# A change to a kernel

A Trainium2 kernel in raw Bass. Each change is traced through the code before it is run; then its result is given, and at the end why.

## The inputs

From the reference program:

~~~python
kernel_name = 'mk_cond_seq_d4_seqx_r4_a5e1bf'
~~~

The reference program's inputs, by name, type and shape:

~~~text
x: float32 [8, 512, 256]
cond_256: float32 [8, 64]
L0_cond_norm_w: float32 [256, 64]
L0_cond_up_w: float32 [2048, 256]
L0_cond_down_w: float32 [256, 1024]
L1_cond_Wd: float32 [128, 256]
L1_cond_bd: float32 [128]
L1_cond_Wu: float32 [256, 128]
L1_cond_bu: float32 [256]
L1_cond_Wdd: float32 [32768, 64]
L1_cond_bdd: float32 [32768]
L1_cond_Wdu: float32 [32768, 64]
L1_cond_bdu: float32 [32768]
L2_cond_attn_gamma_w: float32 [256, 64]
L2_cond_attn_beta_w: float32 [256, 64]
L2_cond_W_q: float32 [256, 256]
L2_cond_W_k: float32 [256, 256]
L2_cond_W_v: float32 [256, 256]
L2_cond_W_o: float32 [256, 256]
L2_cond_attn_alpha_w: float32 [256, 64]
L2_cond_ffn_gamma_w: float32 [256, 64]
L2_cond_ffn_beta_w: float32 [256, 64]
L2_cond_gate_w: float32 [1024, 256]
L2_cond_hidden_w: float32 [1024, 256]
L2_cond_out_w: float32 [256, 1024]
L2_cond_out_b: float32 [256]
L2_cond_ffn_alpha_w: float32 [256, 64]
L3_cond_weight: float32 [256]
L3_cond_bias: float32 [256]
L3_cond_lin_w: float32 [256, 64]
L3_cond_lin_b: float32 [256]
~~~

## The kernel

This version passes the check below. Parts that the changes do not touch are left out, as marked.

~~~python
from contextlib import ExitStack
import concourse.bass as bass
from concourse import mybir
F32 = mybir.dt.float32
F32R = mybir.dt.float32r
BF16 = mybir.dt.bfloat16
ACT = mybir.ActivationFunctionType
ALU = mybir.AluOpType
AX = mybir.AxisListType.X
P = 128
NB, L, D = 8, 512, 256
KD = D // P
C = 64
FF = 1024
KF = FF // P
BN = 128
NH, DH = 16, 16
GH = 4
NG = NH // GH
KT = L // P
NT = NB * KT
# ... lines 22 to 27 left out
LEAD = 7
BLK = 32
MAGIC = 12582912.0
NCHUNK = NB
# ... lines 32 to 45 left out
def build(nc, x, xT, condT, cond_w, vec, up_wT, down_wT, gen_w, gen_base, gen_bias,
          wqT, wkT, wvT, woT, gate_wT, hid_wT, out_wT, outT):
    ctx = ExitStack()
    with ctx:
# ... lines 50 to 58 left out
        xres = sb(ctx, "xres", [P, NB, KD, L])
        gen = sb(ctx, "gen", [P, NB, 512])
        cv = sb(ctx, "cv", [P, 8, KD, NB])
        vecs = sb(ctx, "vecs", [P, 6, KD])
# ... lines 63 to 85 left out
def all_stages(nc, ctx, sb, pb, sem, x, xT, condT, cond_w, vec, up_wT, down_wT,
# ... lines 87 to 89 left out
    with ctx:
        cond_diag = sb(ctx, "cond_diag", [P, 2, NB])
# ... lines 92 to 96 left out
        rms = sb(ctx, "rms", [P, NT])
        r0 = sb(ctx, "r0", [P, NT])
# ... lines 99 to 107 left out
        mx = [sb(ctx, f"mx{i}", [P, BLK]) for i in range(2)]
# ... lines 109 to 112 left out
        first = -(-nc.sbuf_base // 32) * 32
# ... lines 114 to 126 left out
        chunk = [at(f"chunk{i}", [P, 8, L]) for i in range(2)]
# ... lines 128 to 131 left out
        condw = at("condw", [C, 8, D])
# ... lines 133 to 141 left out
        vtmp = at("vtmp", [P, KT, D])
        w_hi["o"] = at("wo_hi", [P, KD, D], F32R)
        w_lo["o"] = at("wo_lo", [P, KD, D], F32R)
        hf = at("hf", [P, KD, L])
        m_hi = at("m_hi", [P, KD, L], F32R)
        m_lo = at("m_lo", [P, KD, L], F32R)
        tmp = at("tmp", [P, L])
# ... lines 149 to 156 left out
        xtok = shared[:].rearrange("p (b t d) -> p b t d", b=NB, t=KT)
# ... lines 158 to 160 left out
        up_lo = at("up_lo", [P, KD, 2 * FF], F32R)
# ... lines 162 to 217 left out
        fgate_ps = [mx_ps[:, n] for n in range(2)]
        wide_ps = [mx_ps, st_ps[0]]
# ... lines 220 to 226 stand in the diff
        S = {n: sem(ctx, "b_" + n) for n in (
            "wv av_zeroed minus vaug_ones raw_hi raw_lo setup "
            "x1_hi x1_lo g_hi g_lo l1d_ps dn_f dn_hi dn_lo l1u_ps x2 sqa addA suma_ps lna rn "
            "t h h_hi h_lo qk_ps qk_hi qk_lo qk0_out qk1_out v_ps vtmp vaug "
            "mx_zeroed mx_ready mx_free mT m_hi m_lo max_out "
            "st_ready exp av_step oaug oden0_out oden1_out opk0_in opk1_in dens_in lnd rcp rec_out den_in on on_hi on_lo op_ps x3 "
            "sqf addF sumf_ps lnf rf").split()}
        ring = [sem(ctx, f"b_ring{g}_loaded") for g in range(NG)]
        mrow = [sem(ctx, f"b_mrow{g}_loaded") for g in range(NG)]
# ... lines 236 to 244 left out
        def flags(j):
            return (j, 0 <= j + 1 < NB, 0 <= j < NB, 0 <= j - 1 < NB, 0 <= j - 2 < NB)
        def opening(step):
            order = [(j, i) for j in (-1, 0) for i in range(NH)]
            taken = [0]
            def upto(j, i):
                while taken[0] < len(order) and order[taken[0]] <= (j, i):
                    step(*flags(order[taken[0]][0]), order[taken[0]][1])
                    taken[0] += 1
# ... lines 254 to 263 left out
        def wait(eng, name, count):
            if not (isinstance(count, int) and count <= 0):
                eng.wait_ge(S[name], count)
# ... lines 267 to 274 left out
        def x_of(b, k):
            return one(xres, b)[:, :, k].rearrange("p a t -> p (a t)")
        def x_all(b):
            return one(xres, b).rearrange("p a k t -> p (a k) t")
# ... lines 279 to 286 stand in the diff
        def groups_of(heads):
            return [(mb, h // GH) for mb, h in heads if h % GH == GH - 1]
        def normalise_heads(engine, eng, f):
            wait(eng, "den_in", 32 * (f + 1))
            for par in range(2):
                eng.wait_ge(S[f"opk{par}_in"], 128 * (f + 1))
            engine.tensor_tensor(opk[:], opk[:], hf[:], ALU.mult).then_inc(S["on"], 1)
# ... lines 294 to 314 left out
        def piece(n, half):
            raw = raw_w[n][:].rearrange("p (k n) -> p k n", k=KF if n == 2 else KD)
            if n == 2:
                rows = slice(half * KF // 2, (half + 1) * KF // 2)
                return raw[:, rows], out_hi[half][:], out_lo[:, rows]
            c = slice(half * FF // 2, (half + 1) * FF // 2)
            hi, lo = ((gate_hi, gate_lo), (hid_hi, hid_lo))[n]
            return raw[:, :, c], hi[:, :, c], lo[:, :, c]
# ... lines 323 to 346 stand in the diff
                if cc == 4:
                    sp.wait_ge(A["x1"], 2 * KT)
# ... lines 349 to 351 left out
            for half in range(2):
                sp.dma_start(gen[:, :, half * 256:(half + 1) * 256],
                             gen_dram[half].rearrange("b p n -> p b n")).then_inc(A["gen_loaded"], 16)
            def load_ring(b, g):
                if isinstance(b, int) and b == 0:
                    sp.wait_ge(A["val_done"], NT if g else NT - KT)
                else:
                    wait_apart(sp, "st_ready", 2 * (NH * (b - 1) + GH * (g + 1)), (S["raw_lo"], 3))
                sp.wait_ge(S[f"qk{g * 2 // NG}_out"], 16 * 2 * STORES * (b + 1))
                for dram, dst in ((qo_dram, qring), (ko_dram, kring)):
                    heads = dram[bass.ds(b, 1), g * GH:(g + 1) * GH, :, :].rearrange(
                        "a (c s) r q -> s (a r) c q", s=2)
                    for s in range(2):
                        sp.dma_start(dst[g][s * HALF:s * HALF + QROWS].bitcast(F32), heads[s]).then_inc(ring[g], 16)
# ... lines 366 to 396 left out
            def spread_sums(f, p):
                if p is not None:
                    wait_apart(sp, "v_ps", 2 * (p + 1), (S["raw_lo"], 3))
# ... lines 400 to 422 left out
            def step(j, has_a, has_p, has_b, has_f, i):
                b, p, f = j - 1, j, j - 2
                if i == 0 and has_b:
                    load_ring(b, 3)
                if i == 0 and has_f:
                    store_heads(f, 2)
                if i in (1, 5, 9) and has_b:
                    store_max(b, (i + 3) // 4)
                if i in (2, 6, 10) and has_b:
                    load_max(b, (i + 2) // 4)
                opens = isinstance(j, int) and j == 0
                if i == 5 and opens:
                    load_ring(p, 0)
                if 2 <= i < 6 and has_p:
                    store_parts(p, i - 2)
                if i == 3 and has_f:
                    store_heads(f, 3)
                if i == 4 and has_f:
                    gather_sums(f)
                if i == 6 and has_f:
                    store_reciprocals(f)
                if i == 7 and has_p and not opens:
                    load_ring(p, 0)
                if i == 7 and has_f:
                    spread_sums(f, p if has_p else None)
                if i == 7 and has_p:
                    load_ring(p, 1)
                    if opens:
                        key_units()
                if i == 10 and has_b:
                    store_heads(b, 0)
                if i == 11 and has_p:
                    load_ring(p, 2)
                if i == 11 and has_b:
                    store_heads(b, 1)
                if i == 13 and has_p:
                    store_max(p, 0)
                if i == 14 and has_p:
                    load_max(p, 0)
            def load_ffn_weights(n):
                if n == 0:
                    wait(sp, "v_ps", 2 * NB)
# ... lines 465 to 478 left out
            for b, par, makes, ends in batches(sp):
                if ends:
                    sp.wait_ge(F["fin"], KD * b)
                    sp.dma_start(outT[bass.ds(b - 1, 1)].rearrange("a (k p) t -> p (a k) t", p=P), x_all(b - 1)) \
                        .then_inc(F["stored"], 16)
            for hh, cs in halves:
                sp.wait_ge(F["fin"], KD * (NB + hh))
                sp.dma_start(outT[NB - 1].rearrange("(k p) t -> p k t", p=P)[:, :, cs], xres[:, NB - 1, :, cs]) \
                    .then_inc(F["stored"], 16)
# ... lines 488 to 494 stand in the diff
            nc.gpsimd.memset(eps5[:], 1e-5).then_inc(A["consts"], 1)
# ... lines 496 to 512 left out
            def step(j, has_a, has_p, has_b, has_f, i):
                a, p, b, f = j + 1, j, j - 1, j - 2
                if i == 0 and has_p:
                    for k in range(KD):
                        wait(pool, "h_hi", KD * p + k + 1)
                        sub(m_lo[:, k], hf[:, k], m_hi[:, k].bitcast(F32)).then_inc(S["h_lo"], 1)
                if isinstance(j, int) and j == 1 and i == 0:
                    pool.wait_ge(S["vaug_ones"], 1)
                if i < KT and has_b:
                    wait(pool, "vtmp", 2 * b + i // 2 + 1)
                    wait_apart(pool, "av_step", 4 * (NG * b - 1) + i + 1, (S["mx_zeroed"], 2))
                    nc.gpsimd.tensor_copy(vaug[:, i, :, 0:DH], vtmp[:, i].rearrange("p (h d) -> p h d", d=DH)) \
                        .then_inc(S["vaug"], 1)
                if i == 1 and has_a:
                    wait(pool, "g_hi", a + 1)
                    sub(g_lo[:], one(gen, a).rearrange("p a n -> p (a n)"), g_hi[:].bitcast(F32)) \
                        .then_inc(S["g_lo"], 1)
                if i == 5 and has_a:
                    wait(pool, "x1_hi", a + 1)
                    sub(m_lo[:], x_all(a), m_hi[:].bitcast(F32)).then_inc(S["x1_lo"], 1)
# ... lines 533 to 539 stand in the diff
                if i == 10 and has_f:
                    low_heads(nc.gpsimd, pool, f)
                if i == 12 and has_a:
                    wait(pool, "sqa", a + 1)
                    nc.gpsimd.tensor_tensor(tmp[:], hf[:, 0], hf[:, 1], ALU.add).then_inc(S["addA"], 1)
                if i == 14 and has_f:
                    wait(pool, "sqf", f + 1)
                    if has_a:
                        wait(pool, "suma_ps", a + 1)
                    nc.gpsimd.tensor_tensor(tmp[:], hf[:, 0], hf[:, 1], ALU.add).then_inc(S["addF"], 1)
                for mb, g in groups_of(heads_of(j, i, has_p, has_b)):
                    split_max(NG * mb + g, mb, g)
                if i == NH - 1 and has_a:
                    wait_apart(pool, "rn", a + 1, (S["mx_zeroed"], 2))
                    if has_f:
                        wait_apart(pool, "addF", f + 1, (S["mx_zeroed"], 2))
                    for k in range(KD):
                        nc.gpsimd.tensor_tensor(hf[:, k], x_of(a, k), rn[:], ALU.mult).then_inc(S["t"], 1)
            for n, w in enumerate("qko"):
                wait(pool, "raw_hi", n + 1)
                sub(w_lo[w][:].rearrange("p k n -> p (k n)"), shared[:, n * 512:(n + 1) * 512],
                    w_hi[w][:].rearrange("p k n -> p (k n)").bitcast(F32)).then_inc(S["raw_lo"], 1)
            opening(step)(0, NH - 1)
            pool.wait_ge(A["down"], NT)
            nc.gpsimd.memset(vaug[:], 1.0).then_inc(S["vaug_ones"], 1)
            for turn in iterations(pool):
                for i in range(NH):
                    step(*turn, i)
            for i in range(NH):
# ... lines 569 to 580 stand in the diff
            def up_high(n):
                act.wait_ge(A[f"up{n}_loaded"], 16)
                nc.scalar.activation(up_hi[:, :, up_cols(n)], up_raw[:, :, up_cols(n)], ACT.Copy) \
                    .then_inc(A["up_hi"], 1)
            def squares(n0, n1):
                for n in range(n0, n1):
                    if n:
                        act.wait_ge(A["sq_chain"], n)
                    nc.scalar.activation(sq[:], xtok[:, n // KT, n % KT], ACT.Square,
                                         accum_out=ssq[:, n:n + 1]).then_inc(A["sq_chain"], 1)
            def roots(n0, n1):
                act.wait_ge(A["sq_chain"], n1)
                act.wait_ge(A["consts"], 4)
                nc.scalar.activation(rms[:, n0:n1], ssq[:, n0:n1], ACT.Sqrt,
                                     bias=eps6[:], scale=1.0 / D).then_inc(A["r0sq"], 1)
            act.wait_ge(A["consts"], 2)
# ... lines 597 to 611 stand in the diff
                act.wait_ge(A["cv"], 2)
                for k in range(KD):
                    nc.scalar.activation(tb[:, k], cv[:, C_LIN, k], ACT.Tanh, bias=vecs[:, V_LB, k:k + 1]) \
                        .then_inc(A["cvx"], 1)
# ... lines 616 to 658 left out
            def step(j, has_a, has_p, has_b, has_f, i):
# ... lines 660 to 676 left out
                if i == 5 and has_a:
                    wait(act, "qk_ps", 4 * a)
                    copy(m_hi[:], x_all(a)).then_inc(S["x1_hi"], 1)
                if i in (6, 7) and has_p:
                    u = i - 6
                    wait(act, "v_ps", 2 * p + u + 1)
                    wait(act, "vaug", KT * p)
                    copy(vtmp[:, 2 * u:2 * u + 2].rearrange("p t n -> p (t n)"), misc[:]).then_inc(S["vtmp"], 1)
                if i == 8 and has_a:
# ... lines 686 to 691 left out
                    copy(dn_hi, tmp[:]).then_inc(S["dn_hi"], 1)
# ... lines 693 to 701 left out
                if has_b:
# ... lines 703 to 708 left out
                    for half in range(2):
                        wait(act, "st_ready", 2 * h + half + 1)
# ... lines 711 to 719 left out
                if i == 0 and has_p:
                    for k in range(KD):
                        wait(act, "h", KD * p + k + 1)
                        copy(m_hi[:, k], hf[:, k]).then_inc(S["h_hi"], 1)
                if i == 1 and has_a:
                    act.wait_ge(A["gend"], a + 1 if isinstance(a, int) else NB)
# ... lines 726 to 728 left out
                    root(rn[:], a + 1, "lna", "rn")
                if i == 11 and has_a:
                    if has_f:
                        wait(act, "on", f + 1)
                    wait_apart(act, "x2", KD * (a + 1), (S["raw_hi"], 3))
                    nc.scalar.activation(hf[:], x_all(a), ACT.Square).then_inc(S["sqa"], 1)
                if i == 13 + behind(j) and has_f:
                    wait(act, "x3", KD * (f + 1))
                    if has_a:
                        wait(act, "addA", a + 1)
                    nc.scalar.activation(hf[:], x_all(f), ACT.Square).then_inc(S["sqf"], 1)
# ... lines 740 to 743 left out
            upto = opening(step)
            for i in range(NB // 2):
                first, last = i == 0, i == NB // 2 - 1
                for c in range(2):
                    for t in range(KT):
                        n = 8 * i + 4 * c + t
                        u = 4 * c + t
                        if n in (29, 30, 31):
                            upto(0, n - 26)
                        if not first or u >= 2:
                            evac_qT(n - 2)
# ... lines 755 to 778 stand in the diff
                            high_weights("o")
                            nc.scalar.activation(wv[:].rearrange("p k n -> p (k n)"), raw[:, 3 * KD * D:4 * KD * D],
                                                 ACT.Copy).then_inc(S["wv"], 1)
                        if n in ACT_PLAN:
# ... lines 783 to 794 stand in the diff
            for b, par, makes, ends in batches(act):
                for f in range(KF):
# ... lines 797 to 810 left out
                    if f == 4 and ends:
                        wait_ffn(act, "d", b)
                        nc.scalar.activation(fsq, d, ACT.Square).then_inc(F["sq"], 1)
# ... lines 814 to 835 left out
            for hh, cs in halves:
                wait_ffn(act, "d", NB + hh)
                nc.scalar.activation(fsq[:, :, cs], d[:, :, cs], ACT.Square).then_inc(F["sq"], 1)
# ... lines 839 to 849 left out
        def _(dve):
            def scaled_x(b):
                if isinstance(b, int):
                    if b < 2:
                        dve.wait_ge(A[f"xT{b}_loaded"], 16)
                    else:
                        dve.wait_ge(A["xT_loaded"], 16 * (NB - 2))
# ... lines 857 to 864 left out
            def low_x(b, par):
                dve.wait_ge(A["xs_hi"], b + 1)
                if not (isinstance(b, int) and b < 2):
                    dve.wait_ge(A["val_done"], 4 * (b - 1))
# ... lines 869 to 885 stand in the diff
            nc.vector.tensor_reduce(wabs[:], down_raw, AX, ALU.add, apply_absolute_value=True) \
                .then_inc(A["down_abs"], 1)
            dve.wait_ge(A["wsum"], 1)
            nc.vector.tensor_scalar(wmean[:], gen_ps[:, 256:257], 1.0 / (D * FF), 1e-5, ALU.mult, ALU.max) \
                .then_inc(A["wq_chain"], 1)
            dve.wait_ge(A["wq_chain"], 1)
            nc.vector.reciprocal(wrec[:], wmean[:]).then_inc(A["wq_chain"], 1)
            nc.vector.tensor_scalar(wdq[:], wmean[:], 1.0 / 127.0, None, ALU.mult).then_inc(A["wq_chain"], 1)
            def quantise_down():
                dve.wait_ge(A["wq_chain"], 3)
                nc.vector.tensor_scalar(down_raw, down_raw, wrec[:], MAGIC, ALU.mult, ALU.add) \
                    .then_inc(A["wq_chain"], 1)
                dve.wait_ge(A["wq_chain"], 4)
                nc.vector.tensor_scalar(down_raw, down_raw, MAGIC, -1.0, ALU.subtract, ALU.max) \
                    .then_inc(A["wq_chain"], 1)
                dve.wait_ge(A["wq_chain"], 5)
                nc.vector.tensor_scalar(dq[:].rearrange("p k n -> p (k n)"), down_raw, 1.0, None, ALU.min) \
                    .then_inc(A["down_q"], 1)
            def later_constants():
                dve.wait_ge(A["base_loaded"], 32)
                nc.vector.scalar_tensor_tensor(out=base[:], in0=bias[:], scalar=0.1, in1=base[:],
                                               op0=ALU.mult, op1=ALU.add).then_inc(A["basev"], 1)
# ... lines 908 to 910 left out
                for k in range(KD):
                    nc.vector.tensor_scalar(c3[:, k], tb[:, k], vecs[:, V_B, k:k + 1], vecs[:, V_W, k:k + 1],
                                            ALU.add, ALU.mult).then_inc(A["c3"], 1)
# ... lines 914 to 917 left out
            def residual(n, b, t):
# ... lines 919 to 921 left out
                nc.vector.scalar_tensor_tensor(
                    out=x1[:], in0=y_ps[:, 0:D], scalar=deq[:, t:t + 1],
                    in1=xtok[:, bass.ds(b, 1), t].rearrange("p a d -> p (a d)"),
                    op0=ALU.mult, op1=ALU.add).then_inc(A["x1"], 1)
            def generated(b):
                if b == 0:
                    dve.wait_ge(A["gen_loaded"], 32)
                nc.vector.scalar_tensor_tensor(out=gen[:, b], in0=gen[:, b], scalar=0.1, in1=base[:],
                                               op0=ALU.mult, op1=ALU.add).then_inc(A["gend"], 1)
            def turn_max(G, g):
                wait(dve, "mx_free", 16 * (G + 1))
                wait(dve, "m_lo", G)
                wait(dve, "mT", G)
                nc.vector.transpose(mT[:], mx[g % 2][:]).then_inc(S["mT"], 1)
            def step(j, has_a, has_p, has_b, has_f, i):
                a, p, b, f = j + 1, j, j - 1, j - 2
                heads = heads_of(j, i, has_p, has_b)
                maxima = [(mb, h, qt) for mb, h in heads for qt in range(KT)]
                def take_maxima(some):
                    for mb, h, qt in some:
                        n = KT * (NH * mb + h) + qt
                        col = (h % 2 * (GH // 2) + h % GH // 2) * KT + qt
                        wait(dve, "mx_ready", n + 1)
                        nc.vector.tensor_reduce(mx[h // GH % 2][:, col:col + 1], mx_ps[:, qt % 2], AX,
                                                ALU.max).then_inc(S["mx_free"], 1)
                early = 1 if i in (1, 2, 10) else 2
                take_maxima(maxima[:early])
                if 2 <= i < 6 and has_p:
                    m = i - 2
                    wait(dve, "qk_hi", 4 * p + m + 1)
                    nc.vector.tensor_tensor(stage[m % 2][:, 1], misc[:], stage[m % 2][:, 0].bitcast(F32),
                                            ALU.subtract).then_inc(S["qk_lo"], 1)
                if i in (10, 11) and has_a:
                    k = i - 10
                    wait(dve, "l1u_ps", KD * a + k + 1)
                    nc.vector.scalar_tensor_tensor(out=x_of(a, k), in0=misc[:],
                                                   scalar=vecs[:, V_BU, k:k + 1], in1=x_of(a, k),
                                                   op0=ALU.add, op1=ALU.add).then_inc(S["x2"], 1)
                if i - behind(j) in (12, 13) and has_f:
                    k = i - behind(j) - 12
                    wait(dve, "op_ps", KD * f + k + 1)
                    nc.vector.scalar_tensor_tensor(out=x_of(f, k), in0=misc[:],
                                                   scalar=cv[:, C_AA, k, bass.ds(f, 1)], in1=x_of(f, k),
                                                   op0=ALU.mult, op1=ALU.add).then_inc(S["x3"], 1)
                take_maxima(maxima[early:])
                for mb, g in groups_of(heads):
                    turn_max(NG * mb + g, g)
# ... lines 969 to 976 stand in the diff
            for i in range(NB // 2):
                first, last = i == 0, i == NB // 2 - 1
                for c in range(2):
                    for t in range(KT):
                        u = 4 * c + t
                        n = 8 * i + u
                        if not first or u >= 2:
                            m = u - 2
                            residual(n - 2, (2 * i + m // KT) if m >= 0 else 2 * i - 1, m % KT)
                        if n in DVE_PLAN:
# ... lines 987 to 993 stand in the diff
                        dve.wait_ge(A["h"], n + 1)
                        nc.vector.tensor_reduce(amax[:], h[:], AX, ALU.max, apply_absolute_value=True) \
# ... lines 996 to 999 left out
                        nc.vector.reciprocal(arc[:], amax[:]).then_inc(A["qchain"], 1)
# ... lines 1001 to 1011 left out
                        if first and u == 0:
                            quantise_down()
                        if first and u == 2:
# ... lines 1015 to 1021 stand in the diff
                            low_x(2 * i + c + 1, 1 - c)
# ... lines 1023 to 1034 stand in the diff
                if stage == 0:
                    wait(dve, "rf", b + 1)
                    for k in range(KD):
                        nc.vector.scalar_tensor_tensor(out=tn[:, k], in0=x_of(b, k),
                                                       scalar=cv[:, C_GF, k, bass.ds(b, 1)],
                                                       in1=gen[:, bass.ds(b, 1)].rearrange("p a n -> p (a n)"),
                                                       op0=ALU.mult, op1=ALU.mult).then_inc(F["t"], 1)
                if stage == 1:
                    for k in range(KD):
                        wait_ffn(dve, "t", KD * b + k + 1)
                        nc.vector.tensor_scalar(ffn_hi[par][:, k], tn[:, k], cv[:, C_BF, k, bass.ds(b, 1)], None,
                                                ALU.add).then_inc(F["h"], 1)
                if stage == 2:
                    for k in range(KD):
                        wait_ffn(dve, "h", 2 * KD * b + k + 1)
                        nc.vector.scalar_tensor_tensor(out=ffn_lo[par][:, k], in0=tn[:, k],
                                                       scalar=cv[:, C_BF, k, bass.ds(b, 1)],
                                                       in1=ffn_hi[par][:, k].bitcast(F32),
                                                       op0=ALU.add, op1=ALU.subtract).then_inc(F["h"], 1)
            def split_weights(n):
                src, hi, lo = piece(*PIECES[n])
                if n < 4:
                    wait(dve, "st_ready", 2 * (NH * (NB - 1) + GH * 2))
                else:
                    wait(dve, "st_ready", 2 * NH * NB)
# ... lines 1060 to 1063 left out
            for turn in iterations(dve):
                for i in range(NH):
                    step(*turn, i)
                    if isinstance(turn[0], int) and turn[0] == NB:
                        if 9 <= i < 13:
                            split_weights(i - 9)
                        if i == 13:
                            wait(dve, "st_ready", 2 * (NH * (NB - 1) + GH * 3))
# ... lines 1072 to 1077 left out
            for b, par, makes, ends in batches(dve):
                for f in range(KF):
# ... lines 1080 to 1109 left out
                    if f == 3 and ends:
                        wait_ffn(dve, "stat", 2 * b - 1)
                        nc.vector.tensor_tensor(d, x_all(b - 1), both(av_ps[:]), ALU.subtract).then_inc(F["d"], 1)
                    if f == 4 and ends:
                        wait_ffn(dve, "sq", b)
                        nc.vector.tensor_tensor(xsum, fsq[:, 0], fsq[:, 1], ALU.add).then_inc(F["added"], 1)
# ... lines 1116 to 1136 left out
            for hh, cs in halves:
                wait_ffn(dve, "sq", NB + hh)
                nc.vector.tensor_tensor(xsum[:, cs], fsq[:, 0, cs], fsq[:, 1, cs], ALU.add).then_inc(F["added"], 1)
# ... lines 1140 to 1143 left out
        def _(pe):
            def cond_products(m0, m1):
                for m in range(m0, m1):
                    for k in range(KD):
                        o = (m * KD + k) * NB
                        ins = nc.tensor.matmul(gen_ps[:, o:o + NB], condw[:, m, k * P:(k + 1) * P],
# ... lines 1150 to 1167 stand in the diff
                        pe.wait_ge(A["up_lo"], split + half)
                    o = col + half * 512
                    steps = [(k, a, w) for k in range(KD)
                             for a, w in hi_lo_passes((xs_hi[par], xs_lo[par]), (up_hi, up_lo))]
# ... lines 1172 to 1196 left out
                ins.then_inc(A["x1T_ps"], 1)
            def generate(cc, r, c):
# ... lines 1199 to 1205 stand in the diff
                    ins = nc.tensor.matmul(gen_ps[32 * ct:32 * ct + 2 * NB, :],
                                           cond_diag[:].rearrange("p a b -> p (a b)"), chunk[c][:, 4 * r + ct],
# ... lines 1208 to 1222 left out
            def mean_square(f):
                take_misc("lnf", f + 1)
                wait(pe, "addF", f + 1)
                nc.tensor.matmul(misc[:], mean_w[:], tmp[:], start=True, stop=True).then_inc(S["sumf_ps"], 1)
            def max_scores(mb, h, qt, wide=False):
                n = KT * (NH * mb + h) + qt
                r = h % 2 * HALF
                if wide:
                    wait(pe, "mx_free", KT * (h - 1) + qt // 2 * 2 + 2)
                    out = wide_ps[qt // 2][:, qt % 2]
                else:
                    wait(pe, "mx_free", n - 1)
# ... lines 1235 to 1238 left out
            def step(j, has_a, has_p, has_b, has_f, i):
# ... lines 1240 to 1244 left out
                if isinstance(j, int) and (j, i) == (-1, 7):
                    pe.wait_ge(A["gen"], ROUNDS * NCHUNK)
                if isinstance(j, int) and (j, i) == (0, 1):
                    wait(pe, "raw_lo", 3)
                    pe.wait_ge(S["wv"], 1)
# ... lines 1250 to 1256 stand in the diff
                for mb, h in heads:
                    mg = h // GH
                    if h % GH == 0:
                        pe.wait_ge(ring[mg], 64 * (mb + 1))
# ... lines 1261 to 1276 left out
                for half in range(2):
                    if has_b:
                        wait(pe, "exp", 2 * (NH * b + i) + half - 1)
# ... lines 1280 to 1306 left out
                if i in (5, 6) and has_p:
# ... lines 1308 to 1313 left out
                    ins.then_inc(S["v_ps"], 1)
# ... lines 1315 to 1333 left out
                if i == 13 and has_a:
                    take_misc("lna", a + 1)
                    wait(pe, "addA", a + 1)
                    nc.tensor.matmul(misc[:], mean_w[:], tmp[:], start=True, stop=True).then_inc(S["suma_ps"], 1)
                if i == 14 and has_f and not behind(j):
                    mean_square(f)
            upto = opening(step)
            free[:] = []
            for i in range(NB // 2):
                first = i == 0
                for c in range(2):
                    for t in range(KT):
# ... lines 1346 to 1349 left out
                        if not first or u:
                            pe.wait_ge(A["gelu"], n)
# ... lines 1352 to 1358 stand in the diff
                        if (n, "gate") in PE_PLAN:
                            upto(*PE_PLAN[n, "gate"])
                        if not first or u:
# ... lines 1362 to 1372 stand in the diff
                        if (n, "val") in PE_PLAN:
                            upto(*PE_PLAN[n, "val"])
            def first_maxima(h):
                if h == 0:
                    pe.wait_ge(A["gelu"], NT)
                    pe.wait_ge(ring[0], 64)
                for qt in range(KT):
# ... lines 1380 to 1399 stand in the diff
            def ffn_product(out, stat, mov, ks, first=True, last=True):
                steps = [(k, s, m) for k in ks for s, m in hi_lo_passes(stat, mov)]
                for n, (k, s, m) in enumerate(steps):
                    ins = nc.tensor.matmul(out, s(k), m(k), start=first and n == 0, stop=last and n == len(steps) - 1)
                return ins
            def gate(b, f, rows):
                n = KF * b + f
                if isinstance(b, int) and n == 0:
                    wait(pe, "mx_free", ALL_SCORES)
# ... lines 1409 to 1420 left out
            wait(pe, "exp", 2 * NH * NB)
# ... lines 1422 to 1471 left out
def kernel(**inputs):
# ... lines 1473 to 1480 left out
    vec = np.stack([bd, fm(a["L1_cond_bu"]), fm(a["L2_cond_out_b"]), fm(a["L3_cond_weight"]),
                    fm(a["L3_cond_bias"]), fm(a["L3_cond_lin_b"])], axis=1)
    cond_w = np.stack([t(a[n]) for n in (
# ... lines 1484 to 1487 left out
    gen_w = np.concatenate([down, up]).reshape(P, NCHUNK, 8, L).transpose(1, 0, 2, 3)
# ... lines 1489 to 1508 left out
~~~

## The check

Each version is built for the chip and then run in the instruction-level simulator with its race detector on. The run must end, and the outputs must be finite and agree with the reference within bounds. A version can fail by a data race, a semaphore race, a deadlock, NaN or inf, wrong values, a read of memory that it has not written, or a refusal by the build. The simulator fills memory that was never written with NaN and refuses most reads of bytes that still belong to an earlier tile.

## Change 1, to the kernel above

~~~diff
--- before.py
+++ after.py
@@ -220,7 +220,7 @@
         fhid_ps = [st_ps[n][:, 0] for n in range(2)]
         fout_ps = [st_ps[n][:, 1] for n in range(2)]
         A = {n: sem(ctx, "a_" + n) for n in (
-            "up0_loaded up1_loaded up2_loaded up3_loaded down_loaded norm_loaded small_loaded cond_zeroed cond_loaded xT0_loaded xT1_loaded x0_loaded xT_loaded x_loaded "
+            "up0_loaded up1_loaded up2_loaded up3_loaded xb1_loaded down_loaded norm_loaded small_loaded cond_zeroed cond_loaded xT0_loaded xT1_loaded x0_loaded xT_loaded x_loaded "
             "chunk0_loaded chunk1_loaded base_loaded consts up_hi up_lo down_abs wsum wq_chain down_q "
             "cond_ps cv cvx c3 sq_chain ssq r0sq r0 xs_f xs_hi xs gate_done gelu val_done h qchain q "
             "qT_ps qT down x1 x1T_ps x1T gen_zeroed gen_ps gen gen0_stored gen1_stored gen_loaded gend basev").split()}
@@ -279,8 +279,8 @@
         def heads_of(j, i, has_p, has_b):
             if isinstance(j, int) and j == 0:
                 return []
-            if isinstance(j, int) and j == 1 and GH + 2 * i < LEAD + i:
-                return [(0, GH + 2 * i), (0, GH + 2 * i + 1)]
+            if isinstance(j, int) and (j, i) == (1, 0):
+                return [(0, LEAD - 1), (0, LEAD)]
             if i + LEAD < NH:
                 return [(j - 1, i + LEAD)] if has_b else []
             return [(j, i + LEAD - NH)] if has_p else []
@@ -323,24 +323,38 @@
         ending = flags(NB + 1)
         @block.sync
         def _(sp):
-            sp.dma_start(xres[:, 0], xT[0].rearrange("(k p) t -> p k t", p=P)).then_inc(A["xT0_loaded"], 16)
-            for n in range(4):
+            def load_up(n):
                 c = up_cols(n)
                 sp.dma_start(up_raw[:, :, c], up_wT[:, c].rearrange("(k p) n -> p k n", p=P)) \
                     .then_inc(A[f"up{n}_loaded"], 16)
-            sp.dma_start(xtok[:, 0], x[0].rearrange("(t p) d -> p t d", p=P)).then_inc(A["x0_loaded"], 16)
+            def load_xT(b):
+                sp.dma_start(xres[:, b], xT[b].rearrange("(k p) t -> p k t", p=P)) \
+                    .then_inc(A[f"xT{b}_loaded" if b < 2 else "xT_loaded"], 16)
+            def load_x(b):
+                sp.dma_start(xtok[:, b], x[b].rearrange("(t p) d -> p t d", p=P)) \
+                    .then_inc(A[("x0_loaded", "xb1_loaded")[b] if b < 2 else "x_loaded"], 16)
+            sp.dma_start(cond_diag[0:C, 0, :], condT).then_inc(A["cond_loaded"], 16)
+            sp.dma_start(condw[:, 0], cond_w[0]).then_inc(A["norm_loaded"], 16)
+            load_xT(0)
+            load_up(0)
+            load_up(1)
+            load_x(0)
+            load_up(2)
+            load_up(3)
             sp.dma_start(down_raw.rearrange("p (k n) -> p k n", k=KF),
                          down_wT.rearrange("(k p) n -> p k n", p=P)).then_inc(A["down_loaded"], 16)
-            for b in range(1, NB):
-                sp.dma_start(xres[:, b], xT[b].rearrange("(k p) t -> p k t", p=P)) \
-                    .then_inc(A["xT1_loaded" if b == 1 else "xT_loaded"], 16)
-                sp.dma_start(xtok[:, b], x[b].rearrange("(t p) d -> p t d", p=P)).then_inc(A["x_loaded"], 16)
+            load_xT(1)
+            load_x(1)
+            sp.wait_ge(A["up_lo"], 4)
+            sp.dma_start(chunk[0][:], gen_w[0]).then_inc(A["chunk0_loaded"], 16)
             sp.dma_start(base[:], gen_base).then_inc(A["base_loaded"], 16)
             sp.dma_start(bias[:], gen_bias).then_inc(A["base_loaded"], 16)
-            sp.wait_ge(A["up_lo"], 4)
-            sp.dma_start(chunk[0][:], gen_w[0]).then_inc(A["chunk0_loaded"], 16)
+            for b in range(2, NB):
+                load_xT(b)
             sp.wait_ge(A["down_q"], 1)
             sp.dma_start(chunk[1][:], gen_w[1]).then_inc(A["chunk1_loaded"], 16)
+            for b in range(2, NB):
+                load_x(b)
             for cc in range(2, NCHUNK):
                 sp.wait_ge(A["gen_ps"], ROUNDS * (cc - 1))
                 sp.dma_start(chunk[cc % 2][:], gen_w[cc]).then_inc(A[f"chunk{cc % 2}_loaded"], 16)
@@ -488,7 +502,6 @@
             sp.wait_ge(F["stored"], 16 * (NB + 1))
         @block.gpsimd
         def _(pool):
-            nc.gpsimd.memset(cond_diag[:], 0.0).then_inc(A["cond_zeroed"], 1)
             nc.gpsimd.memset(ones[:], 1.0).then_inc(A["consts"], 1)
             nc.gpsimd.memset(mean_w[:], 1.0 / D).then_inc(A["consts"], 1)
             nc.gpsimd.memset(eps6[:], 1e-6).then_inc(A["consts"], 1)
@@ -533,7 +546,7 @@
                 if i == 8 and has_a:
                     wait(pool, "dn_hi", a + 1)
                     sub(dn_lo, tmp[:], dn_hi.bitcast(F32)).then_inc(S["dn_lo"], 1)
-                if isinstance(j, int) and j == 0 and i == 9:
+                if isinstance(j, int) and j == 0 and i == 13:
                     split_max(0, 0, 0)
                 if i == 9 and has_f:
                     normalise_heads(nc.gpsimd, pool, f)
@@ -569,12 +582,6 @@
                 step(*ending, i)
         @block.scalar
         def _(act):
-            act.dma_start(condw[:, 0], cond_w[0]).then_inc(A["norm_loaded"], 16)
-            act.wait_ge(A["cond_zeroed"], 1)
-            act.dma_start(cond_diag[0:C, 0, :], condT).then_inc(A["cond_loaded"], 16)
-            act.dma_start(cond_diag[C:2 * C, 1, :], condT).then_inc(A["cond_loaded"], 16)
-            act.dma_start(vecs[:], vec).then_inc(A["small_loaded"], 16)
-            act.dma_start(condw[:, 1:8], cond_w[1:8].rearrange("m c d -> c m d")).then_inc(A["small_loaded"], 16)
             def copy_cond(m0, m1):
                 nc.scalar.activation(cv[:, m0:m1].rearrange("p m k b -> p (m k b)"),
                                      gen_ps[:, m0 * KD * NB:m1 * KD * NB], ACT.Copy).then_inc(A["cv"], 1)
@@ -597,15 +604,18 @@
             nc.scalar.activation(mean_r[:], mean_w[:], ACT.Copy)
             act.wait_ge(A["cond_ps"], 1)
             copy_cond(0, 1)
-            up_high(0)
             act.wait_ge(A["xs_f"], 1)
             nc.scalar.activation(xs_hi[0][:], xs_f[:], ACT.Copy).then_inc(A["xs_hi"], 1)
+            up_high(0)
             up_high(1)
             act.wait_ge(A["x0_loaded"], 16)
             squares(0, KT)
             roots(0, KT)
             up_high(2)
             up_high(3)
+            act.dma_start(condw[:, 1:8], cond_w[1:8].rearrange("m c d -> c m d")).then_inc(A["small_loaded"], 16)
+            act.dma_start(cond_diag[C:2 * C, 1, :], condT).then_inc(A["small_loaded"], 16)
+            act.dma_start(vecs[:], vec).then_inc(A["small_loaded"], 16)
             def later_condition():
                 act.wait_ge(A["cond_ps"], 2)
                 copy_cond(1, 8)
@@ -755,24 +765,29 @@
                         if not first or u >= 3:
                             evac_x1T(n - 3, (2 * i + (u - 3) // KT) if u >= 3 else 2 * i - 1, (t - 3) % KT)
                         act.wait_ge(A["gate_done"], n + 1)
-                        act.wait_ge(A["r0"], 1 if first and u < 4 else 2)
+                        act.wait_ge(A["r0"], 1 + u // KT if first else 4 if n >= 6 * KT else 3)
                         if not first or u:
                             act.wait_ge(A["h"], n)
                         nc.scalar.activation(gelu[:], gate_ps[:], ACT.Gelu,
                                              scale=r0[:, bass.ds(n, 1)]).then_inc(A["gelu"], 1)
-                        if first and u == 0:
-                            later_condition()
                         if t == 1 and not (last and c):
                             act.wait_ge(A["xs_f"], 2 * i + c + 2)
                             nc.scalar.activation(xs_hi[1 - c][:], xs_f[:], ACT.Copy).then_inc(A["xs_hi"], 1)
                         if round_of(n - 1):
                             store_round(*round_of(n - 1))
                         if first and u == 2:
-                            act.wait_ge(A["x_loaded"], 16 * (NB - 1))
-                            squares(KT, 4 * KT)
-                        if first and u == 3:
-                            squares(4 * KT, NT)
-                            roots(KT, NT)
+                            later_condition()
+                            act.wait_ge(A["xb1_loaded"], 16)
+                            squares(KT, 2 * KT)
+                            roots(KT, 2 * KT)
+                        if 4 <= n < 2 + NB:
+                            if n == 4:
+                                act.wait_ge(A["x_loaded"], 16 * (NB - 2))
+                            squares((n - 2) * KT, (n - 1) * KT)
+                        if n == 7:
+                            roots(2 * KT, 6 * KT)
+                        if n == 2 + NB:
+                            roots(6 * KT, NT)
                         if n == 18:
                             high_weights("qk")
                         if n == 19:
@@ -783,12 +798,14 @@
                             upto(*ACT_PLAN[n])
             evac_qT(NT - 2)
             evac_x1T(NT - 3, NB - 1, 1)
-            upto(0, 6)
+            step(*flags(0), 8)
             evac_qT(NT - 1)
             evac_x1T(NT - 2, NB - 1, 2)
-            upto(0, 8)
+            step(*flags(0), 11)
+            step(*flags(0), 14)
             evac_x1T(NT - 1, NB - 1, 3)
-            upto(0, NH - 1)
+            for i in (6, 7):
+                step(*flags(0), i)
             for turn in iterations(act):
                 for i in range(NH):
                     step(*turn, i)
@@ -869,17 +886,18 @@
                 nc.vector.tensor_tensor(xs_lo[par][:], xs_f[:], xs_hi[par][:].bitcast(F32),
                                         ALU.subtract).then_inc(A["xs"], 1)
             nc.vector.memset(gen_ps[:], 0.0).then_inc(A["gen_zeroed"], 1)
+            nc.vector.memset(cond_diag[0:C, 1, :], 0.0).then_inc(A["cond_zeroed"], 1)
+            nc.vector.memset(cond_diag[C:2 * C, 0, :], 0.0).then_inc(A["cond_zeroed"], 1)
             dve.wait_ge(A["cv"], 1)
             nc.vector.tensor_scalar(cv[:, C_NORM], cv[:, C_NORM], 1.0, None, ALU.add).then_inc(A["c3"], 1)
             dve.wait_ge(A["c3"], 1)
             scaled_x(0)
+            low_x(0, 0)
             for n in range(4):
                 dve.wait_ge(A["up_hi"], n + 1)
                 nc.vector.tensor_tensor(up_lo[:, :, up_cols(n)], up_raw[:, :, up_cols(n)],
                                         up_hi[:, :, up_cols(n)].bitcast(F32), ALU.subtract).then_inc(A["up_lo"], 1)
-                if n == 0:
-                    low_x(0, 0)
-                if n == 1:
+                if n == 2:
                     dve.wait_ge(A["r0sq"], 1)
                     nc.vector.reciprocal(r0[:, 0:KT], rms[:, 0:KT]).then_inc(A["r0"], 1)
             dve.wait_ge(A["down_loaded"], 16)
@@ -969,8 +987,8 @@
             def first_maxima(h):
                 for half in range(2):
                     wait(dve, "mx_ready", KT * h + 2 * half + 2)
-                    col = (h % 2 * (GH // 2) + h // 2) * KT + 2 * half
-                    nc.vector.tensor_reduce(mx[0][:, col:col + 2], wide_ps[half][:], AX, ALU.max) \
+                    col = (h % 2 * (GH // 2) + h % GH // 2) * KT + 2 * half
+                    nc.vector.tensor_reduce(mx[h // GH][:, col:col + 2], wide_ps[half][:], AX, ALU.max) \
                         .then_inc(S["mx_free"], 2)
             upto = opening(step)
             dve.wait_ge(S["mx_zeroed"], 2)
@@ -987,7 +1005,7 @@
                             upto(*DVE_PLAN[n])
                         dve.wait_ge(A["val_done"], n + 1)
                         dve.wait_ge(A["gelu"], n + 1)
-                        dve.wait_ge(A["r0"], 1 if first and u < 4 else 2)
+                        dve.wait_ge(A["r0"], 1 + u // KT if first else 4 if n >= 6 * KT else 3)
                         nc.vector.scalar_tensor_tensor(out=h[:], in0=val_ps[:], scalar=r0[:, bass.ds(n, 1)],
                                                        in1=gelu[:], op0=ALU.mult, op1=ALU.mult) \
                             .then_inc(A["h"], 1)
@@ -1015,7 +1033,13 @@
                             later_constants()
                         if first and u == 3:
                             dve.wait_ge(A["r0sq"], 2)
-                            nc.vector.reciprocal(r0[:, KT:NT], rms[:, KT:NT]).then_inc(A["r0"], 1)
+                            nc.vector.reciprocal(r0[:, KT:2 * KT], rms[:, KT:2 * KT]).then_inc(A["r0"], 1)
+                        if first and u == 7:
+                            dve.wait_ge(A["r0sq"], 3)
+                            nc.vector.reciprocal(r0[:, 2 * KT:6 * KT], rms[:, 2 * KT:6 * KT]).then_inc(A["r0"], 1)
+                        if n == 3 + NB:
+                            dve.wait_ge(A["r0sq"], 4)
+                            nc.vector.reciprocal(r0[:, 6 * KT:NT], rms[:, 6 * KT:NT]).then_inc(A["r0"], 1)
                         if t == 0 and not (last and c):
                             scaled_x(2 * i + c + 1)
                         if t == 1 and not (last and c):
@@ -1023,12 +1047,16 @@
                         if 20 <= n < 20 + NB:
                             generated(n - 20)
             residual(NT - 2, NB - 1, 2)
-            for head in range(GH):
-                first_maxima(head)
+            first_maxima(0)
+            step(*flags(0), 10)
+            first_maxima(1)
+            step(*flags(0), 11)
+            first_maxima(2)
+            first_maxima(3)
             turn_max(0, 0)
-            upto(0, 10)
             residual(NT - 1, NB - 1, 3)
-            upto(0, NH - 1)
+            first_maxima(4)
+            first_maxima(5)
             dve.wait_ge(A["x1T"], NT)
             nc.vector.memset(av_ps[:], 0.0).then_inc(S["av_zeroed"], 1)
             def normalise(b, par, stage):
@@ -1150,18 +1178,19 @@
                                                cond_diag[0:C, 0, :], start=True, stop=True)
                 ins.then_inc(A["cond_ps"], 1)
             pe.wait_ge(A["norm_loaded"], 16)
-            pe.wait_ge(A["cond_loaded"], 32)
+            pe.wait_ge(A["cond_loaded"], 16)
             pe.wait_ge(A["gen_zeroed"], 1)
             cond_products(0, 1)
-            def setup_products():
+            def weight_sum():
                 pe.wait_ge(A["cv"], 1)
-                pe.wait_ge(A["small_loaded"], 32)
-                cond_products(1, 8)
-                pe.wait_ge(A["cv"], 2)
                 pe.wait_ge(A["down_abs"], 1)
                 pe.wait_ge(A["consts"], 4)
                 nc.tensor.matmul(gen_ps[:, 256:257], ones[:], wabs[:], start=True, stop=True) \
                     .then_inc(A["wsum"], 1)
+            def later_products():
+                pe.wait_ge(A["wq_chain"], 1)
+                pe.wait_ge(A["small_loaded"], 48)
+                cond_products(1, 8)
             def up(ps, col, par, t, split=None):
                 for half in range(2):
                     if split is not None:
@@ -1199,7 +1228,8 @@
                 if r == 0:
                     pe.wait_ge(A[f"chunk{c}_loaded"], 16 * (cc // 2 + 1))
                 if isinstance(cc, int) and cc == 0 and r == 0:
-                    pe.wait_ge(A["wq_chain"], 1)
+                    pe.wait_ge(A["cond_zeroed"], 2)
+                    pe.wait_ge(A["cv"], 2)
                 else:
                     pe.wait_ge(A["gen"], ROUNDS * cc + r)
                 for ct in range(4):
@@ -1250,7 +1280,7 @@
                 if isinstance(j, int) and (j, i) == (1, 0):
                     pe.wait_ge(S["setup"], 16 * 2 * NG)
                     pe.wait_ge(S["av_zeroed"], 1)
-                    wait(pe, "mx_free", KT * GH)
+                    wait(pe, "mx_free", KT * (LEAD - 1))
                     pe.wait_ge(A["qT"], NT)
                     pe.wait_ge(A["x1"], NT)
                 heads = heads_of(j, i, has_p, has_b)
@@ -1352,7 +1382,7 @@
                         up(gate_ps, FF, c, t, 1 if first and not u else None).then_inc(A["gate_done"], 1)
                         if first and u == 0:
                             pe.wait_ge(A["consts"], 8)
-                        if first and u == 1:
+                        if first and u == 2:
                             pe.wait_ge(A["down_q"], 1)
                         if not first or u >= 2:
                             down(n - 2)
@@ -1362,11 +1392,13 @@
                             pe.wait_ge(A["h"], n)
                         up(val_ps, 0, c, t, 3 if first and not u else None).then_inc(A["val_done"], 1)
                         if first and u == 0:
-                            setup_products()
+                            weight_sum()
                         if not first or u >= 1:
                             transpose_q(n - 1)
                         if not first or u >= 2:
                             transpose_x1(n - 2)
+                        if first and u == 1:
+                            later_products()
                         if round_of(n):
                             cc, r = round_of(n)
                             generate(cc, r, cc % 2)
@@ -1380,20 +1412,24 @@
                     if (h, qt) == (0, 2):
                         pe.wait_ge(A["h"], NT)
                     max_scores(0, h, qt, True)
+            step(*flags(0), 7)
+            first_maxima(0)
             down(NT - 2)
-            first_maxima(0)
-            upto(0, 5)
             transpose_q(NT - 1)
             transpose_x1(NT - 2)
+            step(*flags(0), 9)
             first_maxima(1)
-            upto(0, 7)
+            step(*flags(0), 10)
             first_maxima(2)
             down(NT - 1)
-            upto(0, 9)
             first_maxima(3)
-            upto(0, 10)
+            step(*flags(0), 13)
+            pe.wait_ge(ring[1], 64)
+            first_maxima(4)
             transpose_x1(NT - 1)
-            upto(0, NH - 1)
+            step(*flags(0), 5)
+            first_maxima(5)
+            step(*flags(0), 6)
             for turn in iterations(pe):
                 for i in range(NH):
                     step(*turn, i)
~~~

### Trace

1. The diff, hunk by hunk.
   - Semaphore list: adds `xb1_loaded`.
   - `heads_of`: the (1, 0) turn becomes heads 6 and 7. Turns (1, 1) and (1, 2) use the general rule.
   - SP: loads reordered. `condT` and `condw[:, 0]` move to SP, and `x_loaded` now covers batches 2..7.
   - Pool: `cond_diag` memset removed; `split_max(0, 0, 0)` moves from i = 9 to i = 13.
   - ACT setup: initial DMAs removed. `xs_hi` precedes `up_high(0)`, and three `small_loaded` DMAs follow `up_high(3)`.
   - ACT loop: `r0` counts 1..4, squares spread over n = 2..9, `later_condition` at u = 2.
   - ACT tail: steps 8, 11, 14, then 6, 7.
   - DVE: two memsets of `cond_diag` quarters, early `low_x(0, 0)`, four reciprocals. `first_maxima` writes `mx[h // GH]`; the tail covers heads 0..5 and steps 10, 11.
   - PE: `weight_sum` and `later_products` replace `setup_products`. `generate` waits `cond_zeroed` 2 and `cv` 2, the `mx_free` threshold is 24, and the `down_q` wait is at u = 2. The tail order is 7, 9, 10, 13, 5, 6.

2. Does `cond_diag` have a writer for every byte? DMA fills [0:64, 0] and [64:128, 1]; DVE memsets [0:64, 1] and [64:128, 0]. The four quarters are disjoint. The first product waits `cond_loaded` 16, `later_products` waits `small_loaded` 48 (three DMAs), and `generate` waits `cond_zeroed` 2. Both thresholds are full counts, so the Trainium skill's warning on DMA completion (only the full count means landed) is met. The quarters are closed.

3. Who orders the `gen_ps` bank? `weight_sum` waits `cv` 1, after ACT read columns 0..15. DVE reads column 256 and increments `wq_chain` to 1, and `later_products` waits for it. ACT then reads after `cond_ps` 2, and `generate` waits `cv` 2. PE and its readers alternate on this bank.

4. Can the moved `later_condition` lock? PE issues `later_products` at n = 1, which releases `cond_ps` 2. ACT takes it at u = 2 after gelu 2, which needs `gate_done` 3 from PE at n = 2. A cycle would need `round_of(1)` to be non-empty. Its definition is left out, so that part stays undecided. `vecs` is read by Tanh after `cv` 2, which follows `small_loaded` 48 through PE.

5. Do the `r0` counts match? Roots cover 0..3, 4..7 (u = 2), 8..23 (n = 7) and 24..31 (n = 10). Squares at n = 4 are tiles 8..11, at n = 7 tiles 20..23, at n = 9 tiles 28..31. DVE's reciprocals are at setup, n = 3, 7 and 11. Readers want 1 for n = 0..3, 2 for 4..7, 3 for 8..23, 4 from 24. At n = 8 ACT waits for `r0` 3, and DVE needs nothing later than `r0sq` 3 from ACT's n = 7. No cycle. `x_loaded` is waited at 96, which is six loads.

6. Do the maxima counts match? Heads 0..5 give `mx_free` 6 × 4 = 24 and PE waits KT * 6 = 24. Head 4 goes to `mx[1]` columns 0..3 and head 5 to columns 8..11, the same formula as `take_maxima`. Heads 6 and 7 at (1, 0) bring `mx_free` to 32, which `turn_max(1, 1)` needs. Head 8 follows at i = 1. `ring[1]` is waited at 64 before head 4. The maxima close.

7. Do the reordered opening steps keep the dependency chain for batch 1? At j = 0, a = 1 and p = 0. Visible work: ACT 8 gives `dn_hi`, Pool 8 `dn_lo`, DVE 10 and 11 consume `l1u_ps` and give `x2`, ACT 11 squares, Pool 12 adds, PE 13 `suma_ps`, ACT 14 `rn`, Pool 15 `t`. ACT's loop reached step 5 at n = 31 through `upto(0, n - 26)`. PE's and ACT's tails keep that chain's order, so it advances.

8. The displaced work is the V product: `if i in (5, 6) and has_p:` ending `.then_inc(S["v_ps"], 1)`. It now follows PE step 13. Which buffer does it read? The operand lines are left out. The printed ones narrow it. Batch 0's h lives in `hf`, with the split in `m_hi` and `m_lo` made by `copy(m_hi[:, k], hf[:, k])` and `sub(m_lo[:, k], ...)`. No semaphore in the list names a further copy of h.
   - ACT step 5 overwrites `m_hi` after `wait(act, "qk_ps", 4 * a)` only, with no V wait. V in `m_hi` would therefore race already in the passing order.
   - SP's `spread_sums` waits `v_ps`, 2 * (p + 1), and delivers the values that `normalise_heads` takes from `hf`, after `den_in`. That wait fits a V product that reads `hf`.
   So `hf` is the indicated operand.

9. What protected `hf` before? ACT step 11, `nc.scalar.activation(hf[:], x_all(a), ACT.Square)`, waits `x2` 4. `x2` follows `l1u_ps`, which PE made after steps 5 and 6. The Trainium skill states that matmuls start and complete in program order, so `x2` implied that V had read `hf`. Pool step 15, which writes `hf[:, k]` with `x_of(a, k) * rn`, waits only `rn` 2, and that followed PE step 13 and so also V.

10. What protects it now? PE order is 7, 9, 10, 13, then `first_maxima(4)`, `transpose_x1(NT - 1)`, 5, `first_maxima(5)`, 6. `x2` 4 arrives before step 5, so ACT's squares of batch 1 overwrite batch 0's h. PE step 13 waits `addA` 2, which follows `sqa`, so that write is ordered before the V read and spoils its value.
    Pool step 15 needs `rn` 2, which ACT step 14 makes once PE 13 is done. None of its waits names `v_ps`. The misc handover before V can at most show that `lna` consumed the mean, and that comes before `rn` and `t`. So Pool's write to `hf` and PE's steps 5 and 6 reading it are unordered in both directions.

11. Could Pool's later `split_max` supply the order? At i = 13 it depends on `turn_max(0, 0)`, hence on heads 0..3, all issued before PE step 5. At i = 15 no wait reaches back to V. If V read `m_hi` or `m_lo` instead, ACT step 5 and Pool step 5 have replaced those for batch 1 as well, so that alternative gives no rescue.

12. Weighing. The condition, r0 and maxima changes hold on the printed lines; `round_of(1)` stays unseen. The strongest fault is V moved past its operand's overwrite: wrong data for batch 0, together with an unordered Pool write against PE's read. The race detector should meet the unordered pair before the outputs are compared. The main doubt is the left-out operand of V. The forecast is a data race on `hf`, with wrong values as the second candidate.

Verdict before the run: it fails with a data race (chance of passing: 22 in 100).

### Result

The version failed with a data race.

~~~text
RaceCondition: Single-core race (core 0)
WRITE(hf_68) without proper synchronization with prior op READ(hf_68) which is PE instruction #1496, but this WRITE is only synchronized with PE instructions through #1489.
Prior Instruction I-7831 :  PE Matmult wait:S[b_lna]>=2 out=[dt.float32@misc_ps_45_set:[[512, 128], [1, 256]]] in=[dt.float32@wv_59_set:[[512, 128], [1, 256]], dt.float32@hf_68_set:[[1024, 128], [1, 128]]] start_tensor_calc=True stop_tensor_calc=False tile_size=(128, 128) tile_position=(0, 0) 
Current Instruction I-980 :  PL TensorTensor wait:S[b_rn]>=2 out=[dt.float32@hf_68_set:[[1024, 128], [1, 512]]] in=[dt.float32@xres_1_set+1024:[[8192, 128], [1, 512]], dt.float32@rn_62_set:[[512, 128], [1, 512]]] op=AluOpType.mult  update:S[b_t]++1
~~~

## Trying a fix

Step 10 of the trace found it: PE I-7831, the V matmul behind `b_lna` 2, reads `hf_68`; Pool I-980 writes it behind `b_rn` 2, covering PE only to #1489, not #1496. V must precede the products that release `x2`, protecting batch 0's values too.

~~~diff
--- before.py
+++ after.py
@@ -799,12 +799,11 @@
             evac_qT(NT - 2)
             evac_x1T(NT - 3, NB - 1, 1)
-            step(*flags(0), 8)
             evac_qT(NT - 1)
             evac_x1T(NT - 2, NB - 1, 2)
+            for i in (6, 7, 8):
+                step(*flags(0), i)
             step(*flags(0), 11)
             step(*flags(0), 14)
             evac_x1T(NT - 1, NB - 1, 3)
-            for i in (6, 7):
-                step(*flags(0), i)
             for turn in iterations(act):
                 for i in range(NH):
@@ -1413,9 +1412,10 @@
                         pe.wait_ge(A["h"], NT)
                     max_scores(0, h, qt, True)
-            step(*flags(0), 7)
             first_maxima(0)
             down(NT - 2)
             transpose_q(NT - 1)
             transpose_x1(NT - 2)
+            for i in (5, 6, 7):
+                step(*flags(0), i)
             step(*flags(0), 9)
             first_maxima(1)
@@ -1428,7 +1428,5 @@
             first_maxima(4)
             transpose_x1(NT - 1)
-            step(*flags(0), 5)
             first_maxima(5)
-            step(*flags(0), 6)
             for turn in iterations(pe):
                 for i in range(NH):
~~~

Both V products now precede the products behind `x2`, so ACT step 11 and Pool step 15 overwrite `hf` only after V has read it. ACT takes both evacuations first, then steps 6, 7 and 8 in PE's order, so the `misc` handovers should not deadlock. The counts stay the same. The risk is a left-out wait in the tail, or a second fault in the maxima or setup hunks that the race hid. Chance of passing: 77 in 100.

The patched version passed the check.

The run confirms that the race is gone and that no second fault fails the check; the patched version was not run on a chip. The patch cures the fault, but gives up V's late place and step 7's place ahead of `first_maxima(0)`. "V must precede the products that release `x2`" is too strong: by the printed waits, another buffer for ACT's squares, with a `v_ps` wait in Pool step 15, would also order V's reads. No hunk was tested alone.

## Why change 1 failed

A compute engine's write must be ordered after another engine's earlier read of its bytes; that rule comes from the message. Before the change the PE tail issued step 5 by `upto(0, 5)` and step 6 by `upto(0, 7)`, so with PE's matmuls in program order `x2` and `rn` both implied V's reads. A chip would be harmed: by the code's waits, V of batch 0 reads squares there, or values Pool is overwriting.

The trace in hindsight. Steps 9 and 10 decided it, and they hold. Step 8 rested on a left-out operand, inferred as `hf`; the message confirms it. Step 10's view of the `misc` handover is also confirmed: the matmul's wait does not hold Pool back. ACT's early squares in `hf` were not reported; the patched version does not have them, since V now precedes the products behind `x2`. The failing run stopped at the race, so its wrong values were never compared. `round_of(1)` in step 4 stays unseen, though the patched version keeps those lines and its run ended, so no lock arises there in the simulator.

To carry over. When products are moved later on PE, list every later writer of their operands on other engines and check whether its wait was satisfied only through PE's old order. Each such write needs a wait on the moved product or on something ordered after it, another buffer, or the product back ahead of what releases the write. A wait serves only where the moved product does not itself come after that write: here PE step 13 waits for the sum of ACT's squares before V, so a `v_ps` wait in front of the squares would deadlock.
